# A change to a kernel

A Trainium2 kernel in Tile. Each change is traced through the code before it is run; then its result is given, and at the end why.

## The inputs

From the reference program:

~~~python
kernel_name = 'mk_xattn_ffn_d2_seqx_r8_c159d5'
~~~

The reference program's inputs, by name, type and shape:

~~~text
x: float32 [32, 64, 512]
ctx_4096: float32 [32, 64, 512]
mask_BxSxS2_ff1: float32 [32, 64, 64]
mask_1x1xSxS2_ff0: float32 [1, 1, 64, 64]
L0_xattn_wq: float32 [512, 4096]
L0_xattn_wk: float32 [512, 1024]
L0_xattn_wv: float32 [512, 1024]
L0_xattn_wo: float32 [4096, 512]
L0_ffn_qweight_gu: uint32 [64, 2752]
L0_ffn_qzeros_gu: uint32 [4, 344]
L0_ffn_scales_gu: float32 [4, 2752]
L0_ffn_g_idx_gu: int32 [512]
L0_ffn_qweight_down: uint32 [172, 512]
L0_ffn_qzeros_down: uint32 [10, 64]
L0_ffn_scales_down: float32 [10, 512]
L0_ffn_g_idx_down: int32 [1376]
L1_xattn_q_proj_w: float32 [4096, 512]
L1_xattn_k_proj_w: float32 [1024, 512]
L1_xattn_v_proj_w: float32 [1024, 512]
L1_xattn_o_proj_w: float32 [512, 4096]
L1_xattn_q_norm_w: float32 [128]
L1_xattn_k_norm_w: float32 [128]
L1_ffn_Wq: float32 [64, 512]
L1_ffn_Wr: float32 [48, 64]
L1_ffn_aux_keys: float32 [128, 64]
L1_ffn_aux_values: float32 [128, 512]
L1_ffn_Wvd: float32 [32, 512]
L1_ffn_Wvu: float32 [512, 32]
L1_ffn_Wu1: float32 [128, 512]
L1_ffn_bu1: float32 [128]
L1_ffn_Wu2: float32 [1, 128]
L1_ffn_bu2: float32 [1]
L1_ffn_gate_w1: float32 []
L1_ffn_gate_bias: float32 []
L1_ffn_log_rel: float32 [128]
~~~

## The kernel

This version passes the check below. Parts that the changes do not touch are left out, as marked.

~~~python
import math
from contextlib import ExitStack
import concourse.bass as bass
import concourse.tile as tile
from concourse import mybir
from concourse.masks import make_identity
from concourse._compat import with_exitstack
F32 = mybir.dt.float32
BF16 = mybir.dt.bfloat16
I32 = mybir.dt.int32
U32 = mybir.dt.uint32
U8 = mybir.dt.uint8
AF = mybir.ActivationFunctionType
ALU = mybir.AluOpType
AX = mybir.AxisListType
P = 128
D = 512
KT = D // P
S = 64
HD = 128
NKV = 8
GQ = 4
CH = 512
NB = CH // S
NH = NB // 4
KB = 32
KH = S // KB
TT = CH // P
HC = CH // 2
NBLK = 7
INTER = 1376
FG = 256
NSLOT = 128
BOT = 64
RDIM = 48
VB = 32
EPS = 1e-5
BIG = 3.0e38
@with_exitstack
def tile_xattn_ffn_2_layers(ctx: ExitStack, tc: tile.TileContext, a: dict, out: bass.AP):
    nc = tc.nc
    x_d = a["x"]
    NTOK = x_d.shape[0]
    NCH = NTOK // CH
    NT = NTOK // P
    const = ctx.enter_context(tc.tile_pool(name="const", bufs=1))
    xp = ctx.enter_context(tc.tile_pool(name="xp", bufs=1))
    wp = ctx.enter_context(tc.tile_pool(name="wp", bufs=2))
    ap_ = ctx.enter_context(tc.tile_pool(name="ap", bufs=2))
    sm = ctx.enter_context(tc.tile_pool(name="sm", bufs=2))
    psp = ctx.enter_context(tc.tile_pool(name="psp", bufs=6, space=bass.MemoryType.PSUM))
    def mm_tile(name):
        return psp.tile([P, CH], F32, tag="mm", name=name)
    def st_tile(name):
        return psp.tile([P, 2, CH], F32, tag="st", name=name, bufs=1)
    def m2_tile(name):
        return ap_.tile([P, CH], F32, tag="m2", name=name, bufs=4)
    def half_tile(name):
        return ap_.tile([P, CH], F32, tag="half", name=name, bufs=4)
    def q_tile(name):
        return ap_.tile([P, 4, CH], F32, tag="q", name=name, bufs=1)
    def o_tile(name):
        return ap_.tile([P, NBLK, 2, HC], F32, tag="o", name=name, bufs=1)
    def w_tile(name):
        return wp.tile([P, NBLK, 2, HC], F32, tag="w", name=name, bufs=2)
    def wkv_tile(name):
        return wp.tile([P, 2 * CH], F32, tag="wkv", name=name, bufs=1)
    def ctx_tile(name):
        return xp.tile([P, KT, CH], F32, tag="ctx", name=name, bufs=2)
    def tmp_tile(name):
        return ap_.tile([P, 2, CH], F32, tag="tmp", name=name)
    def sp_tile(name):
        return ap_.tile([P, 2, CH], F32, tag="sp", name=name, bufs=1)
    x_sb, xnT = [], []
    for c in range(NCH):
        x_sb.append(xp.tile([P, TT, D], F32, tag=f"x{c}", name=f"x{c}"))
        xnT.append(xp.tile([P, NBLK, 2, HC], F32, tag=f"xnT{c}", name=f"xnT{c}"))
    def load_x(c, q):
        for t in range(TT):
            q.dma_start(x_sb[c][:, t, :], x_d[(c * TT + t) * P : (c * TT + t + 1) * P, :])
    def load_ctx(c, name):
        t = ctx_tile(f"ctxT{name}")
        nc.sync.dma_start(
            t, a["ctxT"][:, c * CH : (c + 1) * CH].rearrange("(k p) t -> p k t", p=P)
        )
        return t
    load_x(0, nc.scalar)
    cosT = const.tile([P, KH, 4, KB], F32, tag="cosT", name="cosT")
    sinT = const.tile([P, KH, 4, KB], F32, tag="sinT", name="sinT")
    ident = const.tile([P, P], F32, tag="ident", name="ident")
    make_identity(nc, ident)
    nhalf = const.tile([P, 20], F32, tag="nhalf", name="nhalf")
    nc.gpsimd.memset(nhalf, -0.5)
    neg = const.tile([P, 2], F32, tag="neg", name="neg")
    nc.gpsimd.memset(neg[:, 0:1], -1.0e9 * math.sqrt(HD))
    nc.gpsimd.memset(neg[:, 1:2], -BIG)
    sh = const.tile([P, 1], I32, tag="sh", name="sh")
    nc.gpsimd.iota(sh, pattern=[[0, 1]], base=0, channel_multiplier=1)
    nc.vector.tensor_scalar(sh, sh, 7, 2, ALU.bitwise_and, ALU.logical_shift_left)
    minv = const.tile([P, NCH, NH * KH, S], U8, tag="minv", name="minv")
    mraw = {}
    def load_mask(c):
        w = NH * KH * S
        mraw[c] = m2_tile(f"mraw{c}")
        nc.sync.dma_start(mraw[c][:, 0:w], a["mask1"][:, c * w : (c + 1) * w])
    def mask_flags(c):
        w = NH * KH * S
        nc.vector.tensor_scalar(
            minv[:, c].rearrange("p f q -> p (f q)"), mraw[c][:, 0:w], 0.0, None, ALU.is_equal
        )
    mask0 = const.tile([P, KH, S], F32, tag="mask0", name="mask0")
    fold = const.tile([P, KB], F32, tag="fold", name="fold")
    nc.gpsimd.memset(fold, 0.0)
    for j in range(4):
        nc.vector.tensor_copy(fold[j * KB : (j + 1) * KB, :], ident[j * KB : (j + 1) * KB, j * KB : (j + 1) * KB])
    ones = const.tile([P, 1], F32, tag="ones", name="ones")
    nc.gpsimd.memset(ones, 1.0)
    wqk = const.tile([P, 2], F32, tag="wqk", name="wqk")
    def key_weight():
        nc.vector.scalar_tensor_tensor(
            wqk[:, 0:1], wqk[:, 0:1], math.sqrt(HD), wqk[:, 1:2], ALU.mult, ALU.mult
        )
    PRODUCTS = {1: (0, 0), 2: (1, 2), 3: (6, 3), 4: (3, 6), 5: (4, 4), 6: (5, 5), 7: (2, 1)}
    def left_sums(t, width=HC, engine=nc.gpsimd):
        b = [t[:, k, :, 0:width] for k in range(NBLK)]
        tt = engine.tensor_tensor
        tt(b[4], b[2], b[3], ALU.add)
        tt(b[5], b[4], b[0], ALU.subtract)
        tt(b[2], b[0], b[2], ALU.subtract)
        return tt(b[6], b[1], b[5], ALU.subtract).ins
    def right_sums(t):
        b = [t[:, k] for k in range(NBLK)]
        tt = nc.gpsimd.tensor_tensor
        tt(b[4], b[1], b[0], ALU.subtract)
        tt(b[5], b[3], b[4], ALU.subtract)
        tt(b[1], b[3], b[1], ALU.subtract)
        tt(b[6], b[2], b[5], ALU.subtract)
    def product(which, ps, left, right, widths=(P, P), first=True):
        l, r = PRODUCTS[which]
        pv = ps.rearrange("p (m n) -> p m n", m=2)
        for m, w in enumerate(widths):
            for k in range(2):
                nc.tensor.matmul(
                    pv[0:w, m, :],
                    left[:, l, k, m * P : m * P + w],
                    right[:, r, k, :],
                    start=(first and m == 0 and k == 0),
                    stop=(k == 1),
                    skip_group_check=True,
                )
    def quarters(n, left, right, done, widths=(P, P)):
        size = (slice(0, widths[0]), slice(0, len(widths) * HC))
        def mul(which, ps=None):
            new = ps is None
            if new:
                ps = mm_tile(f"P{which}_{n}")
            product(which, ps, left, right, widths, first=new)
            return ps
        def copy(which, ps):
            t = half_tile(f"h{which}_{n}")
            nc.scalar.copy(t[size], ps[size])
            return t
        x = mul(1)
        p1 = copy(1, x)
        done(0, 0, p1, mul(2))
        mul(6, x)
        u2 = copy(2, x)
        w = mul(5)
        p5 = copy(5, w)
        mul(3, w)
        done(0, 1, u2, w)
        mul(7, x)
        u3 = copy(3, x)
        done(1, 1, p5, x)
        done(1, 0, u3, mul(4))
    def rsqrt(dst, src):
        nc.gpsimd.tensor_tensor(dst, src, nhalf[:, : src.shape[-1]], ALU.pow)
    norms = {}
    def norm_stats(c, name):
        st = sm.tile([P, TT, 6], F32, tag="st", name=f"st{name}{c}")
        mv = sm.tile([P, TT, 2], F32, tag="mv", name=f"mv{name}{c}")
        ve = sm.tile([P, TT], F32, tag="ve", name=f"ve{name}{c}")
        rs = sm.tile([P, TT], F32, tag="rs", name=f"rs{name}{c}")
        for t in range(TT):
            nc.vector.bn_stats(st[:, t, :], x_sb[c][:, t, :])
            nc.vector.bn_aggr(mv[:, t, :], st[:, t, :])
        nc.vector.tensor_scalar(ve, mv[:, :, 1], EPS, None, ALU.add)
        rsqrt(rs, ve)
        norms[c] = mv, rs
    def norm_apply(c, name, each=None):
        mv, rs = norms[c]
        for t in range(TT):
            xn = m2_tile(f"xn{name}{c}_{t}")
            ins = nc.vector.tensor_scalar(
                xn, x_sb[c][:, t, :], mv[:, t, 0:1], rs[:, t : t + 1], ALU.subtract, ALU.mult
            )
            pt = mm_tile(f"xt{name}{c}_{t}")
            for k in range(KT):
                nc.tensor.transpose(
                    pt[:, k * P : (k + 1) * P], xn[:, k * P : (k + 1) * P], ident
                )
            at = (t % 2) * P
            nc.scalar.copy(
                xnT[c][:, t // 2 : 4 : 2, :, at : at + P],
                pt.rearrange("p (j k t) -> p j k t", j=2, k=2),
            )
            if each is not None:
                each(c, t, xn)
        if each is None:
            right_sums(xnT[c])
        return ins.ins
    def by_seq(t):
        return t.rearrange("p j t -> p (j t)").rearrange("p (b h q) -> p b h q", b=NB, h=GQ)
    def spread(name, cols):
        out = m2_tile(name)
        nc.vector.transpose(
            out.rearrange("p (g q) -> p g q", q=KB), cols.unsqueeze(2).to_broadcast([P, 16, KB])
        )
        return out
    def key_blocks(kT):
        return kT.rearrange("p (f e j k) -> p f e j k", f=NH, j=4, e=KH)
    class Attention:
        def __init__(self, layer):
            self.L = layer
            self.wq, self.wkv, self.wo = {}, {}, {}
            self.names = (
                ("L0_wq", "L0_wk", "L0_wv", "L0_wo")
                if layer == 0
                else ("L1_wqT", "L1_wkT", "L1_wvT", "L1_woT")
            )
        def load_in(self, g):
            self.load_kv(g)
            self.load_q(g)
        def load_q(self, g):
            w = w_tile(f"wq{self.L}_{g}")
            src = a[self.names[0]][:, g * GQ * HD : (g + 1) * GQ * HD].rearrange(
                "(j k p) (i n) -> i j p k n", j=2, p=P, i=2
            )
            for i in range(2):
                for j in range(2):
                    nc.sync.dma_start(w[:, 2 * i + j], src[i, j])
            self.wq[g] = w
        def load_kv(self, g):
            kv = wkv_tile(f"wkv{self.L}_{g}").rearrange("p (k j n) -> p k j n", k=KT, j=2)
            for j, n in enumerate(self.names[1:3]):
                nc.sync.dma_start(
                    kv[:, :, j, :],
                    a[n][:, g * HD : (g + 1) * HD].rearrange("(k p) n -> p k n", p=P),
                )
            self.wkv[g] = kv
        def load_out(self, g):
            w = w_tile(f"wo{self.L}_{g}")
            src = a[self.names[3]][g * GQ * HD : (g + 1) * GQ * HD, :].rearrange(
                "(j k p) (i n) -> j i p k n", j=2, p=P, i=2
            )
            for j in range(2):
                for i in range(2):
                    ins = nc.sync.dma_start(w[:, 2 * j + i], src[j, i])
            self.wo[g] = w
            self.loaded = ins.ins
        def project_k(self, g, c, ctxT):
            n = f"{self.L}_{g}_{c}"
            wkv = self.wkv[g]
            kT = ap_.tile([P, CH], F32, tag="kT", name=f"kT{n}", bufs=1)
            ps = mm_tile(f"pk{n}")
            for k in range(KT):
                nc.tensor.matmul(
                    ps, wkv[:, k, 0, :], ctxT[:, k, :], start=(k == 0), stop=(k == KT - 1)
                )
            if self.L == 0:
                self.rotate(
                    f"rk{n}",
                    ps,
                    lambda t: kT if t is None else t,
                    lambda t: t.rearrange("p (f w) -> p f w", f=NH),
                    lambda tab: tab.rearrange("p e j k -> p (e j k)")
                    .unsqueeze(1)
                    .to_broadcast([P, NH, 4 * S]),
                )
                return kT, None
            ksq = tmp_tile(f"ksq{n}")[:, 0, :]
            nc.scalar.activation(ksq, ps, AF.Square)
            nc.vector.tensor_scalar(kT, ps, wqk[:, 0:1], None, ALU.mult)
            return kT, ksq
        def project_v(self, g, c, ctxT):
            n = f"{self.L}_{g}_{c}"
            wkv = self.wkv[g]
            v = ap_.tile([P, TT, HD], F32, tag="v", name=f"v{n}")
            ps = mm_tile(f"pv{n}")
            for t in range(TT):
                for k in range(KT):
                    nc.tensor.matmul(
                        ps[:, t * HD : (t + 1) * HD],
                        ctxT[:, k, t * P : (t + 1) * P],
                        wkv[:, k, 1, :],
                        start=(k == 0),
                        stop=(k == KT - 1),
                    )
            nc.scalar.copy(v.rearrange("p t d -> p (t d)"), ps)
            return v
        def rotate(self, name, src, dst, view, over):
            t = tmp_tile(name)
            h = HD // 2
            for lo, hi in ((0, h), (h, HD)):
                nc.scalar.copy(t[lo:hi, 1], src[HD - hi : HD - lo])
            x = t[:, 0] if src.space == bass.MemoryType.PSUM else src
            nc.vector.tensor_tensor(view(x), view(src), over(cosT), ALU.mult)
            nc.vector.tensor_tensor(view(t[:, 1]), view(t[:, 1]), over(sinT), ALU.mult)
            nc.gpsimd.tensor_tensor(dst(None), dst(x), dst(t[:, 1]), ALU.add)
        def project_q(self, g, c):
# ... lines 311 to 316 left out
                def quarter(i, f, x, y):
                    nc.vector.tensor_tensor(x, x, y, ALU.add)
                    self.rotate(
                        f"rq{n}_{i}{f}",
                        x,
                        lambda t: qT[:, 4 * f : 4 * f + 4, 2 * i : 2 * i + 2, :]
                        if t is None
                        else t.rearrange("p (h j q) -> p j h q", h=2, j=4),
                        lambda t: t.rearrange("p (b e k) -> p b e k", e=KH, k=KB),
                        lambda tab: tab[:, :, 0].unsqueeze(1).to_broadcast([P, NB, KH, KB]),
                    )
            else:
                part = sm.tile([P, 2, NH, 2 * 4 * KH], F32, tag="part", name=f"part{n}")
                def quarter(i, f, x, y):
                    q = qT[:, 4 * f : 4 * f + 4, 2 * i : 2 * i + 2, :]
                    xv, yv = (t.rearrange("p (h j q) -> p j h q", h=2, j=4) for t in (x, y))
                    nc.vector.tensor_tensor(q, xv, yv, ALU.add)
                    q2 = m2_tile(f"q2{n}_{i}{f}")
                    nc.scalar.activation(
                        q2.rearrange("p (j h q) -> p j h q", j=4, h=2), q, AF.Square
                    )
                    nc.vector.tensor_reduce(
                        part[:, i, f], q2.rearrange("p (g q) -> p g q", q=KB), AX.X, ALU.add,
                        apply_transpose=True,
                    )
            quarters(n, self.wq[g], xnT[c], quarter)
            return qT, part
        def norms(self, g, c, ksq, part):
# ... lines 345 to 347 left out
            NQ, NK = NH * GQ * KH, NH * KH
            pm = mm_tile(f"pm{n}")
            for t in range(NK):
                nc.tensor.matmul(
                    pm[:, NQ + t : NQ + t + 1], ksq[:, t * P : (t + 1) * P], ones,
                    start=True, stop=True,
                )
            p6 = part.rearrange("p i f (j x) -> p j i f x", j=4)
            for j in range(4):
                nc.tensor.matmul(
                    pm[j * KB : (j + 1) * KB, 0:NQ].rearrange("p (f i x) -> p i f x", f=NH, i=2),
                    fold,
                    p6[:, j],
                    start=True,
                    stop=True,
                )
            qs = sm.tile([P, NQ + NK], F32, tag="qs", name=f"qs{n}")
            qr = sm.tile([P, NQ + NK], F32, tag="qr", name=f"qr{n}")
            nc.vector.tensor_scalar(qs, pm[:, 0 : NQ + NK], HD * EPS, None, ALU.add)
            rsqrt(qr, qs)
            return spread(f"rb{n}", qr[:, 0:NQ]), qr[:, NQ:]
        def scores(self, g, c, kT, qT):
# ... lines 370 to 373 left out
            for f in range(NH):
                for e in range(KH):
                    for j in range(4):
                        nc.tensor.matmul(
                            s5[j * KB : (j + 1) * KB, f, e],
                            kT[:, f, e, j],
                            qT[:, f * 4 + j].rearrange("p h q -> p (h q)"),
                            start=True,
                            stop=True,
                        )
            return st
        def softmax(self, g, c, st, scales):
            n = f"{self.L}_{g}_{c}"
            W = GQ * S
            s5 = st.rearrange("p f (e w) -> p f e w", e=KH)
            def per_query(t):
                return t.rearrange("p (f w) -> p f w", f=NH).unsqueeze(2).to_broadcast([P, NH, KH, W])
            s = sp_tile(f"s{n}")
            sv = s.rearrange("p f (e w) -> p f e w", e=KH)
            if self.L == 0:
                sh4 = [P, NH * KH, GQ, S]
                nc.vector.copy_predicated(
                    st.rearrange("p f (e h q) -> p (f e) h q", e=KH, h=GQ),
                    minv[:, c].unsqueeze(2).to_broadcast(sh4),
                    neg[:, 0:1].unsqueeze(2).unsqueeze(3).to_broadcast(sh4),
                )
                src = s5
                scale = 1.0 / math.sqrt(HD)
            else:
                rb, kr = scales
                for f in range(NH):
# ... lines 405 to 414 left out
                    sf = s[:, f].rearrange("p (e h q) -> p e h q", e=KH, h=GQ)
                    ins = nc.gpsimd.tensor_tensor(
                        sf, sf, mask0.unsqueeze(2).to_broadcast(sh4), ALU.add
                    )
                self.pooled = ins.ins
                src = sv
                scale = 1.0
            yield
            def over_keys(name, t, op):
                r = sm.tile([P, NH, KH, W // KB], F32, tag="r2", name=f"r2{name}")
                nc.vector.tensor_reduce(
                    r.rearrange("p f e g -> p (f e g)"),
                    t.rearrange("p f e (g q) -> p (f e g) q", q=KB),
                    AX.X,
                    op,
                    apply_transpose=True,
                )
                m = sm.tile([P, NH, W // KB], F32, tag="m1", name=f"m1{name}")
                nc.vector.tensor_tensor(m, r[:, :, 0], r[:, :, 1], op)
                return m.rearrange("p f g -> p (f g)")
            mx = over_keys(f"x{n}", src, ALU.max)
            yield
            nc.vector.tensor_tensor(sv, src, per_query(spread(f"mb{n}", mx)), ALU.subtract)
            sf = s.rearrange("p f w -> p (f w)")
            nc.scalar.activation(sf, sf, AF.Exp, scale=scale)
            yield
            sums = over_keys(f"s{n}", sv, ALU.add)
            nc.vector.reciprocal(sums, sums)
            ib = spread(f"ib{n}", sums)
            for f in range(NH):
                nc.gpsimd.tensor_tensor(
                    sv[:, f],
                    sv[:, f],
                    ib[:, f * W : (f + 1) * W].unsqueeze(1).to_broadcast([P, KH, W]),
                    ALU.mult,
                )
            yield sv
        def values(self, g, c, v, probs):
            n = f"{self.L}_{g}_{c}"
            v = v.rearrange("p (f e) d -> p f e d", f=NH)
            W = GQ * S
            oT = o_tile(f"oT{n}")
            o5 = oT[:, 0:4].rearrange("p b h (j q) -> p j (b h) q", j=4)
            po = [mm_tile(f"po{n}_{j}") for j in range(4)]
            for f in range(NH):
                for e in range(KH):
                    for j in range(4):
                        rows = slice(j * KB, (j + 1) * KB)
                        nc.tensor.matmul(
                            po[j][:, f * W : (f + 1) * W],
                            v[rows, f, e],
                            probs[rows, f, e],
                            start=(e == 0),
                            stop=(e == KH - 1),
                        )
            for j in range(4):
                ins = nc.scalar.copy(o5[:, j], po[j].rearrange("p (x q) -> p x q", q=S))
            self.copied = ins.ins
            return oT
        def out_product(self, g, c, oT, which, ps=None):
            new = ps is None
            if new:
                ps = mm_tile(f"O{which}_{self.L}_{g}_{c}")
            product(which, ps, oT, self.wo[g], first=new)
            return ps
        def out_add(self, c, rows, cols, ps, over=None):
            x = x_sb[c].rearrange("p (i t) (j w) -> p i t j w", i=2, j=2)
            dst = x[:, rows] if cols is None else x[:, :, :, cols] if rows is None else x[:, rows, :, cols]
            src = ps.rearrange("p (t w) -> p t w", t=2)
            if over is not None:
                src = src.unsqueeze(over).to_broadcast(dst.shape)
            self.added = nc.vector.tensor_tensor(dst, dst, src, ALU.add).ins
        def output_first(self, g, c, oT):
            x = self.out_product(g, c, oT, 1)
            self.out_add(c, 0, 0, x)
            self.out_add(c, 0, 0, self.out_product(g, c, oT, 2))
            return g, c, oT, x
        def output_rest(self, g, c, oT, x, pieces=None, middle=lambda: None):
            at = (0, 1, 2, 4) if self.L == 0 else (0, 2, 2, 4)
            result = []
            def behind(k):
                if pieces is not None:
                    for _ in range(at.count(k)):
                        result[:] = [next(pieces)]
            behind(0)
            z = self.out_product(g, c, oT, 4)
            behind(1)
            self.out_add(c, 1, 0, z)
            self.out_product(g, c, oT, 6, x)
            self.out_add(c, 0, 1, x)
            behind(2)
            middle()
            self.out_add(c, None, 1, self.out_product(g, c, oT, 5), 1)
            behind(3)
            self.out_add(c, 0, 1, self.out_product(g, c, oT, 3))
            behind(4)
            self.out_product(g, c, oT, 7, x)
            self.out_add(c, 1, None, x, 2)
            return result[0] if result else None
        def start(self):
            left_sums(self.wq[0], engine=nc.vector if self.L == 0 else nc.gpsimd)
            k = self.project_k(0, 0, self.ctx)
            self.v = self.project_v(0, 0, self.ctx)
            self.state = k, self.project_q(0, 0)
        def run(self, hooks, joined, after, between=lambda c: None, tail=lambda: None, late={}):
            steps = [(g, c) for g in range(NKV) for c in range(NCH)]
            def ctx_of(i):
                return load_ctx(steps[i][1], f"{self.L}_{steps[i][0]}_{steps[i][1]}")
# ... lines 523 to 527 left out
            st = self.scores(0, 0, kT, qT)
            for i, (g, c) in enumerate(steps):
                more = i + 1 < len(steps)
                if c == NCH - 1 and g + 1 < NKV:
                    self.load_kv(g + 1)
                for hook in hooks.get((g, c), ()):
                    hook()
                ctx_next = ctx_of(i + 2) if i + 2 < len(steps) else None
                if g == NKV - 1 and c > 1:
                    between(c - 2)
                pieces = self.softmax(g, c, st, scales)
                def middle():
                    if c == NCH - 1 and g + 1 < NKV:
                        with tc.issue_after(self.pooled):
                            left_sums(self.wq[g + 1])
                if before is not None:
                    probs = self.output_rest(*before, pieces, middle)
                    with tc.issue_after(self.added):
                        for hook in late.get((g, c), ()):
                            hook()
                else:
                    *_, probs = pieces
                if c == 0 and g > 0:
                    self.load_out(g)
                done = before is not None and before[0] == NKV - 1
                if done:
                    joined(before[1])
                if more:
                    kT, ksq = self.project_k(*steps[i + 1], ctxT)
                    if c == 0:
                        right_sums(self.wo[g])
                    qT, part = self.project_q(*steps[i + 1])
                    if c == NCH - 2 and g + 1 < NKV:
                        self.load_q(g + 1)
                else:
                    tail()
                if done:
                    after(before[1])
                oT = self.values(g, c, v, probs)
                if more:
                    scales = self.norms(*steps[i + 1], ksq, part)
                self.pooled = left_sums(oT)
                if more:
                    v = self.project_v(*steps[i + 1], ctxT)
# ... lines 572 to 578 left out
    R_GS, R_GZ, R_DS, R_DZ = 0, 32, 64, 96
    NG, NGD = a["scales_gu"].shape[0], a["scales_down"].shape[0]
    ffn = {}
    def ffn_constants():
        both = const.tile([P, 3 * INTER], BF16, tag="c8", name="szoh")
        sz, oh = both[:, 0 : 2 * INTER], both[:, 2 * INTER :]
        pidx = const.tile([P, 3], F32, tag="pidx", name="pidx")
        for base, cnt, parts in ((R_GS, NG, 3), (R_GZ, NG, 1), (R_DS, NGD, 3), (R_DZ, NGD, 1)):
            rows = slice(base, base + parts * cnt)
            idx, p1, p2 = (pidx[rows, k : k + 1] for k in range(3))
            nc.gpsimd.iota(
                idx,
                pattern=[[0, 1]],
                base=0,
                channel_multiplier=1,
                allow_small_or_imprecise_dtypes=True,
            )
            nc.vector.tensor_scalar(p1, idx, float(cnt), -1.0, ALU.is_ge, ALU.mult)
            nc.vector.tensor_scalar(p2, idx, float(2 * cnt), -1.0, ALU.is_ge, ALU.mult)
            for p_ in (p1, p2):
                nc.vector.scalar_tensor_tensor(idx, p_, float(cnt), idx, ALU.mult, ALU.add)
        for base, cnt, name in ((R_GS, NG, "scales_gu"), (R_DS, NGD, "scales_down")):
            rows = slice(base, base + 3 * cnt)
            _, p1, p2 = (pidx[rows, k : k + 1] for k in range(3))
            total = a[name].shape[1]
            for at in range(0, total, CH):
                w = min(CH, total - at)
                s = tmp_tile(f"{name}{at}")
                v, part = s[rows, 0, 0:w], s[:, 1, :].bitcast(BF16)[rows, 0:w]
                for k in range(3):
                    nc.sync.dma_start(
                        s[base + k * cnt : base + (k + 1) * cnt, 0, 0:w], a[name][:, at : at + w]
                    )
                for by in (p1, p2):
                    nc.vector.tensor_copy(part, v)
                    nc.vector.scalar_tensor_tensor(v, part, by, v, ALU.mult, ALU.add)
                nc.vector.tensor_copy(sz[rows, at : at + w], v)
                yield
        qz = m2_tile("qz").bitcast(U32)
        zi = m2_tile("zi").bitcast(U32)
        for base, cnt, name in ((R_GZ, NG, "qzeros_gu"), (R_DZ, NGD, "qzeros_down")):
            w = a[name].shape[1]
            rows = slice(base, base + cnt)
            nc.sync.dma_start(qz[rows, 0:w], a[name])
            zv = sz[rows, 0 : 8 * w].rearrange("p (w e) -> p w e", e=8)
            for e in range(8):
                nc.vector.tensor_scalar(
                    zi[rows, 0:w],
                    qz[rows, 0:w],
                    4 * e,
                    15,
                    ALU.logical_shift_right,
                    ALU.bitwise_and,
                )
                nc.vector.tensor_copy(zv[:, :, e], zi[rows, 0:w])
                if e % 2 == 1:
                    yield
# ... lines 636 to 640 left out
        ):
            rows = slice(base, base + parts * cnt)
            total = a[name].shape[1]
            for at in range(0, total, CH):
                w = min(CH, total - at)
                gt = tmp_tile(f"{name}{base}_{at}")
                gv, o = gt[rows, 0, 0:w].bitcast(I32), gt[rows, 1, 0:w]
                nc.sync.dma_start(
                    gv, a[name][0:1, at : at + w].to_broadcast([parts * cnt, w])
                )
                nc.vector.tensor_scalar(o, gv, 0.0, float(cnt), ALU.is_lt, ALU.mult)
                nc.vector.tensor_tensor(o, o, gv, ALU.add)
                nc.vector.tensor_scalar(o, o, 0.0, float(cnt - 1), ALU.max, ALU.min)
                nc.vector.tensor_scalar(
                    oh[rows, at : at + w], o, pidx[rows, 0:1], None, ALU.is_equal
                )
                yield
        ffn["sz"], ffn["oh"] = sz, oh
    groups = [(f, min(FG, INTER - f)) for f in range(0, INTER, FG)]
    wgu, wd = {}, {}
    def ffn_tiles(i):
        f0, fw = groups[i]
        return [(f, min(P, f0 + fw - f)) for f in range(f0, f0 + fw, P)]
    def ffn_load(i):
        f0, fw = groups[i]
        w = w_tile(f"wgu{i}")
        for k in range(KT):
            for j in range(2):
                nc.sync.dma_start(
                    w[:, 2 * j + k // 2, k % 2, 0:fw].bitcast(U32),
                    a["qweight_gu"][16 * k : 16 * k + 16, j * INTER + f0 : j * INTER + f0 + fw]
                    .unsqueeze(1)
                    .to_broadcast([16, 8, fw]),
                )
        wgu[i] = w
    def ffn_load_down(i):
        d = (
            q_tile(f"wd{i}")[:, 0:2]
            if i % 2 == 0
            else o_tile(f"wd{i}").rearrange("p b h w -> p b (h w)")[:, 0:2]
        )
        for t, (f, w_) in enumerate(ffn_tiles(i)):
            nc.sync.dma_start(
                d[0:w_, t, :].bitcast(U32),
                a["qweight_down"][f // 8 : (f + w_) // 8, :]
                .unsqueeze(1)
                .to_broadcast([w_ // 8, 8, D]),
            )
        wd[i] = d
    def dequant(w, sc_ps, z_ps):
        wi = w.bitcast(U32)
        nc.vector.scalar_tensor_tensor(w, wi, 1.0, z_ps, ALU.subtract, ALU.subtract)
        nc.vector.tensor_tensor(w, w, sc_ps, ALU.mult)
    def nibbles(w, rows):
        wi = w.bitcast(U32)
        nc.vector.tensor_scalar(
            wi, wi, sh[0:rows, :].bitcast(U32), 15, ALU.logical_shift_right, ALU.bitwise_and
        )
    def ffn_dequant(i, what=None):
        f0, fw = groups[i]
        sz, oh = ffn["sz"], ffn["oh"]
        w, d = wgu[i], wd[i]
        for k in range(KT) if what is None else {0: (0, 1), 1: (2, 3)}.get(what, ()):
            wk = w[:, k // 2 : 4 : 2, k % 2, 0:fw]
            nibbles(wk, P)
            pp = [mm_tile(f"pgz{i}_{k}_{side}") for side in range(2)]
            for side, rows in enumerate((slice(R_GS, R_GS + 3 * NG), slice(R_GZ, R_GZ + NG))):
                nc.tensor.matmul(
                    pp[side][:, 0 : 2 * fw],
                    oh[rows, k * P : (k + 1) * P],
                    sz[rows, :].rearrange("p (j f) -> p j f", j=2)[:, :, f0 : f0 + fw],
                    start=True,
                    stop=True,
                )
            pv = [x[:, 0 : 2 * fw].rearrange("p (j f) -> p j f", j=2) for x in pp]
            dequant(wk, pv[0], pv[1])
        if what in (None, 1):
            left_sums(w, fw)
        for t, (f, w_) in enumerate(ffn_tiles(i)) if what in (None, 2) else ():
            nibbles(d[0:w_, t, :], w_)
            pp = [mm_tile(f"pdz{i}_{t}_{side}") for side in range(2)]
            for side, rows in enumerate((slice(R_DS, R_DS + 3 * NGD), slice(R_DZ, R_DZ + NGD))):
                nc.tensor.matmul(
                    pp[side][0:w_, :], oh[rows, f : f + w_], sz[rows, 0:D], start=True, stop=True
                )
            dequant(d[0:w_, t, :], pp[0][0:w_, :], pp[1][0:w_, :])
    def ffn_up(i, c):
        hT = tmp_tile(f"hT{i}_{c}")
        widths = [w_ for _, w_ in ffn_tiles(i)]
        size = (slice(0, widths[0]), slice(0, len(widths) * HC))
        def quarter(j, half, x, y):
            x, y = x[size], y[size]
            nc.vector.tensor_tensor(x, x, y, ALU.add)
            h = hT[0 : widths[0], 0 : len(widths), half * HC : (half + 1) * HC]
            xv = x.rearrange("p (t w) -> p t w", w=HC)
            if j == 0:
                nc.scalar.activation(xv, xv, AF.Silu)
                held[half] = xv
            else:
                nc.gpsimd.tensor_tensor(h, held[half], xv, ALU.mult)
        held = {}
        quarters(f"{i}_{c}", wgu[i], xnT[c], quarter, widths)
        return hT
    def ffn_down(i, c, hT):
        tiles = ffn_tiles(i)
        for tk in range(TT):
            p = mm_tile(f"pd{i}_{c}_{tk}")
            for t, (f, w_) in enumerate(tiles):
                nc.tensor.matmul(
                    p,
                    hT[0:w_, t, tk * P : (tk + 1) * P],
                    wd[i][0:w_, t, :],
                    start=(t == 0),
                    stop=(t == len(tiles) - 1),
                )
            nc.vector.tensor_tensor(x_sb[c][:, tk, :], x_sb[c][:, tk, :], p, ALU.add)
    def ffn_run(hooks, joined, last):
        steps = [(i, c) for i in range(len(groups)) for c in range(NCH)]
        pending = None
        def down():
            ffn_down(*pending)
            if pending[0] == len(groups) - 1:
                joined(pending[1])
        for i, c in steps:
            hT = ffn_up(i, c)
            for hook in hooks.get((i, c), ()):
                hook()
            if pending is not None:
                down()
            pending = (i, c, hT)
            if c == 0 and i + 1 < len(groups):
                ffn_load(i + 1)
                ffn_load_down(i + 1)
            if c > 0 and i + 1 < len(groups):
                ffn_dequant(i + 1, c - 1)
        last()
        down()
    mem = {}
    def mem_constants(behind):
        fc = const.tile([P, KT * (BOT + P) + D + 3 * NSLOT + 5], F32, tag="c8", name="fc")
        tp = ctx_tile("memtmp").rearrange("p a b -> p (a b)")
        at = [0, 0]
        def carve(which, rows, width):
            src = (fc, tp)[which]
            s = src[0:rows, at[which] : at[which] + width]
            at[which] += width
            return s
        q = nc.sync
# ... lines 789 to 803 left out
        with tc.issue_after(behind):
            q.dma_start(mem["wq"], a["WqT"].rearrange("(k p) n -> p k n", p=P))
            q.dma_start(mem["wu1"], a["Wu1T"].rearrange("(k p) n -> p k n", p=P))
            q.dma_start(mem["lr"], a["log_rel"].to_broadcast([P, NSLOT]))
            q.dma_start(mem["wu2"], a["Wu2T"])
            q.dma_start(mem["bu1"], a["bu1"])
            q.dma_start(mem["gw"], a["gate_w1"].to_broadcast([P, 1]))
            q.dma_start(mem["gb"], a["gate_bias"].to_broadcast([P, 1]))
            q.dma_start(mem["bu2"], a["bu2"].to_broadcast([P, 1]))
            q.dma_start(keys, a["keysT"])
            q.dma_start(wr, a["Wr"])
# ... lines 815 to 817 left out
            q.dma_start(wvu, a["WvuT"])
        p = mm_tile("prk")
        nc.tensor.matmul(p[0:RDIM, 0:NSLOT], wrT, keys, start=True, stop=True)
        nc.vector.tensor_copy(rk, p[0:RDIM, 0:NSLOT])
        p = mm_tile("pm2")
        nc.tensor.matmul(p[0:BOT, 0:NSLOT], wr, rk, start=True, stop=True)
        nc.vector.tensor_copy(mem["m2"][:, 0:NSLOT], p[0:BOT, 0:NSLOT])
        nc.vector.tensor_copy(mem["m2"][:, NSLOT : 2 * NSLOT], keys)
        p = mm_tile("pv2")
        for k in range(KT):
            nc.tensor.matmul(
                p[0:VB, 0:NSLOT], wvd[:, k, :], valT[:, k, :], start=(k == 0), stop=(k == KT - 1)
            )
        nc.vector.tensor_copy(v2, p[0:VB, 0:NSLOT])
        p = mm_tile("pv3")
        nc.tensor.matmul(p, v2, wvu, start=True, stop=True)
        nc.vector.tensor_copy(mem["v3"], p)
        mem["vst"] = const.tile([P, NT, 2], F32, tag="vst", name="vst")
        mem["lrn"] = const.tile([P, NT], F32, tag="lrn", name="lrn")
        mem["sums"] = const.tile([P, NT], F32, tag="msums", name="msums")
    def mem_each(c, t, xn):
        g = c * TT + t
        st = sm.tile([P, 6], F32, tag="st2", name=f"st2_{g}")
        nc.vector.bn_stats(st, xn)
        nc.vector.bn_aggr(mem["vst"][:, g, :], st)
        nc.gpsimd.tensor_tensor(x_sb[c][:, t, :], x_sb[c][:, t, :], xn, ALU.add)
    def blocks(c, k):
        return xnT[c][:, k].rearrange("p h w -> p (h w)")
    def mem_weights(c, behind=lambda: None):
        def project(ps, w):
            for half in range(2):
                for k in range(KT):
                    nc.tensor.matmul(
                        ps[:, half * HC : (half + 1) * HC],
                        w[:, k, :],
                        xnT[c][:, 2 * (k // 2) + half, k % 2, :],
                        start=(k == 0),
                        stop=(k == KT - 1),
                    )
        py = mm_tile(f"pqy_{c}")
        project(py[0:BOT], mem["wq"])
        qy = m2_tile(f"qy{c}")
        nc.vector.tensor_copy(qy[0:BOT, :], py[0:BOT, :])
        p = mm_tile(f"pu1_{c}")
        project(p, mem["wu1"])
        behind()
        pr = st_tile(f"pr{c}").rearrange("p j (t n) -> p (j t) n", t=2)
        for t in range(TT):
            nc.tensor.matmul(
                pr[:, t, :], qy[0:BOT, t * P : (t + 1) * P], mem["m2"], start=True, stop=True
            )
        gT = m2_tile(f"gT{c}")
        nc.scalar.activation(gT, p, AF.Gelu_apprx_tanh, bias=mem["bu1"])
        pl = mm_tile(f"pl{c}")
        for t in range(TT):
            nc.tensor.matmul(
                pl[:, t : t + 1], gT[:, t * P : (t + 1) * P], mem["wu2"], start=True, stop=True
            )
        nc.vector.tensor_copy(mem["lrn"][:, c * TT : (c + 1) * TT], pl[:, 0:TT])
        bc = [P, TT, NSLOT]
        lr = mem["lr"].unsqueeze(1).to_broadcast(bc)
        r, rr, att = (blocks(c, k).rearrange("p (t n) -> p t n", t=TT) for k in (4, 5, 6))
        nc.vector.scalar_tensor_tensor(
            r, pr[:, :, 0:NSLOT], 1.0 / math.sqrt(RDIM), lr, ALU.mult, ALU.add
        )
        nc.vector.scalar_tensor_tensor(
            att, pr[:, :, NSLOT : 2 * NSLOT], 1.0 / math.sqrt(BOT), lr, ALU.mult, ALU.add
        )
        top = sm.tile([P, TT, 8], F32, tag="top", name=f"top{c}")
# ... lines 887 to 889 left out
        left = sm.tile([P, TT, NSLOT], U8, tag="left", name=f"left{c}", bufs=1)
# ... lines 891 to 895 left out
    def mem_softmax(c, behind=None):
# ... lines 897 to 900 left out
        mx = sm.tile([P, TT], F32, tag="mx", name=f"mmx{c}")
# ... lines 902 to 921 left out
    def g_tile(n, w):
        return sm.tile([P, w], F32, tag=f"g_{n}", name=f"g_{n}", bufs=1)
    def mem_mean():
        ones = m2_tile("ones")[:, 0:P]
        nc.gpsimd.memset(ones, 1.0)
        lv, rec = g_tile("lv", NT), g_tile("rec", 1)
        nc.scalar.activation(lv, mem["vst"][:, :, 1], AF.Ln, bias=1.0)
        p = mm_tile("plv")
        nc.tensor.matmul(p[:, 0:NT], ones, lv, start=True, stop=True)
        nc.vector.tensor_reduce(rec, p[:, 0:NT], AX.X, ALU.add)
        nc.vector.tensor_scalar(rec, rec, 1.0 / NTOK, 1e-6, ALU.mult, ALU.add)
        nc.vector.reciprocal(rec, rec)
        mem["lv"], mem["rec"] = lv, rec
    def mem_gate(name, c0, c1):
        cols = slice(c0 * TT, c1 * TT)
        u, sg, gate = (g_tile(f"{n}{name}", (c1 - c0) * TT) for n in ("u", "sg", "gate"))
        def sigmoid(src):
            nc.scalar.activation(sg, src, AF.Exp, scale=-1.0)
            nc.vector.tensor_scalar(sg, sg, 1.0, None, ALU.add)
            nc.vector.reciprocal(sg, sg)
# ... lines 942 to 989 left out
    first = norm_apply(0, "a")
    att0.start()
    def behind_first(c):
        with tc.issue_after(first):
            mask_flags(c)
            if c == 0:
                key_weight()
            if c < last:
                load_mask(c + 1)
                norm_stats(c + 1, "a")
                norm_apply(c + 1, "a")
# ... lines 1001 to 1011 left out
    def load_second():
        att1.load_in(0)
        att1.ctx = load_ctx(0, "second")
        att1.load_out(0)
# ... lines 1016 to 1038 left out
def kernel(**inputs):
# ... lines 1040 to 1043 left out
    B, S_, D_ = i["x"].shape
# ... lines 1045 to 1048 left out
    def tables(t):
        keys = np.broadcast_to(t.reshape(-1, KH, 1, KB), (HD, KH, 4, KB))
        return keys.reshape(HD, KH, 4, KB)
# ... lines 1052 to 1100 left out
    for name, arr in arrays.items():
        arr = np.ascontiguousarray(arr)
        feeds[f"in_{name}"] = arr
        aps[name] = nc.dram_tensor(
            f"in_{name}", arr.shape, mybir.dt.from_np(arr.dtype), kind="ExternalInput"
        ).ap()
    out = nc.dram_tensor("out_0", (B * S_, D_), F32, kind="ExternalOutput").ap()
# ... lines 1108 to 1112 left out
~~~

## The check

Each version is built for the chip and then run in the instruction-level simulator with its race detector on. The run must end, and the outputs must be finite and agree with the reference within bounds. A version can fail by a data race, a semaphore race, a deadlock, NaN or inf, wrong values, a read of memory that it has not written, or a refusal by the build. The simulator fills memory that was never written with NaN and refuses most reads of bytes that still belong to an earlier tile. Tile gives a tile its slot at its first write; tiles of one tag take their slots in the order in which the code first writes them, while other ready work may be reordered; a deadlock over slots is found when the kernel is built.

## Change 1, to the kernel above

~~~diff
--- before.py
+++ after.py
@@ -139,13 +139,13 @@
         l, r = PRODUCTS[which]
         pv = ps.rearrange("p (m n) -> p m n", m=2)
         for m, w in enumerate(widths):
-            for k in range(2):
+            for k in range(left.shape[2]):
                 nc.tensor.matmul(
                     pv[0:w, m, :],
                     left[:, l, k, m * P : m * P + w],
                     right[:, r, k, :],
                     start=(first and m == 0 and k == 0),
-                    stop=(k == 1),
+                    stop=(k == left.shape[2] - 1),
                     skip_group_check=True,
                 )
     def quarters(n, left, right, done, widths=(P, P)):
@@ -173,6 +173,13 @@
         u3 = copy(3, x)
         done(1, 1, p5, x)
         done(1, 0, u3, mul(4))
+    def join(c, rows, cols, ps, over=None):
+        x = x_sb[c].rearrange("p (i t) (j w) -> p i t j w", i=2, j=2)
+        dst = x[:, rows] if cols is None else x[:, :, :, cols] if rows is None else x[:, rows, :, cols]
+        src = ps.rearrange("p (t w) -> p t w", t=2)
+        if over is not None:
+            src = src.unsqueeze(over).to_broadcast(dst.shape)
+        return nc.vector.tensor_tensor(dst, dst, src, ALU.add).ins
     def rsqrt(dst, src):
         nc.gpsimd.tensor_tensor(dst, src, nhalf[:, : src.shape[-1]], ALU.pow)
     norms = {}
@@ -478,12 +485,7 @@
             product(which, ps, oT, self.wo[g], first=new)
             return ps
         def out_add(self, c, rows, cols, ps, over=None):
-            x = x_sb[c].rearrange("p (i t) (j w) -> p i t j w", i=2, j=2)
-            dst = x[:, rows] if cols is None else x[:, :, :, cols] if rows is None else x[:, rows, :, cols]
-            src = ps.rearrange("p (t w) -> p t w", t=2)
-            if over is not None:
-                src = src.unsqueeze(over).to_broadcast(dst.shape)
-            self.added = nc.vector.tensor_tensor(dst, dst, src, ALU.add).ins
+            self.added = join(c, rows, cols, ps, over)
         def output_first(self, g, c, oT):
             x = self.out_product(g, c, oT, 1)
             self.out_add(c, 0, 0, x)
@@ -674,17 +676,19 @@
                 )
         wgu[i] = w
     def ffn_load_down(i):
-        d = (
-            q_tile(f"wd{i}")[:, 0:2]
+        home = (
+            q_tile(f"wd{i}").rearrange("p a w -> p (a w)")
             if i % 2 == 0
-            else o_tile(f"wd{i}").rearrange("p b h w -> p b (h w)")[:, 0:2]
+            else o_tile(f"wd{i}").rearrange("p b h w -> p (b h w)")
         )
+        d = home[:, 0 : NBLK * HC].rearrange("p (b k w) -> p b k w", b=NBLK, k=1)
         for t, (f, w_) in enumerate(ffn_tiles(i)):
             nc.sync.dma_start(
-                d[0:w_, t, :].bitcast(U32),
+                d[0:w_, 2 * t : 2 * t + 2, 0, :].bitcast(U32),
                 a["qweight_down"][f // 8 : (f + w_) // 8, :]
                 .unsqueeze(1)
-                .to_broadcast([w_ // 8, 8, D]),
+                .to_broadcast([w_ // 8, 8, D])
+                .rearrange("r e (j w) -> r e j w", j=2),
             )
         wd[i] = d
     def dequant(w, sc_ps, z_ps):
@@ -717,21 +721,28 @@
         if what in (None, 1):
             left_sums(w, fw)
         for t, (f, w_) in enumerate(ffn_tiles(i)) if what in (None, 2) else ():
-            nibbles(d[0:w_, t, :], w_)
+            dt = d[0:w_, 2 * t : 2 * t + 2, 0, :]
+            nibbles(dt, w_)
             pp = [mm_tile(f"pdz{i}_{t}_{side}") for side in range(2)]
             for side, rows in enumerate((slice(R_DS, R_DS + 3 * NGD), slice(R_DZ, R_DZ + NGD))):
                 nc.tensor.matmul(
                     pp[side][0:w_, :], oh[rows, f : f + w_], sz[rows, 0:D], start=True, stop=True
                 )
-            dequant(d[0:w_, t, :], pp[0][0:w_, :], pp[1][0:w_, :])
+            dequant(dt, *(x[0:w_, :].rearrange("p (j w) -> p j w", j=2) for x in pp))
+        if what in (None, 2) and fw == FG:
+            right_sums(d)
     def ffn_up(i, c):
-        hT = tmp_tile(f"hT{i}_{c}")
+        if len(ffn_tiles(i)) == 2:
+            hT = ctx_tile(f"hT{i}_{c}").rearrange("p a b -> p (a b)")[:, 0 : NBLK * HC]
+        else:
+            hT = tmp_tile(f"hT{i}_{c}").rearrange("p a b -> p (a b)")
+        hT = hT.rearrange("p (b k w) -> p b k w", k=1, w=HC)
         widths = [w_ for _, w_ in ffn_tiles(i)]
         size = (slice(0, widths[0]), slice(0, len(widths) * HC))
         def quarter(j, half, x, y):
             x, y = x[size], y[size]
             nc.vector.tensor_tensor(x, x, y, ALU.add)
-            h = hT[0 : widths[0], 0 : len(widths), half * HC : (half + 1) * HC]
+            h = hT[0 : widths[0], 2 * half : 2 * half + len(widths), 0, :]
             xv = x.rearrange("p (t w) -> p t w", w=HC)
             if j == 0:
                 nc.scalar.activation(xv, xv, AF.Silu)
@@ -740,19 +751,39 @@
                 nc.gpsimd.tensor_tensor(h, held[half], xv, ALU.mult)
         held = {}
         quarters(f"{i}_{c}", wgu[i], xnT[c], quarter, widths)
+        if len(widths) == 2:
+            left_sums(hT)
         return hT
     def ffn_down(i, c, hT):
         tiles = ffn_tiles(i)
+        if len(tiles) == 2:
+            def mul(which, ps=None):
+                new = ps is None
+                if new:
+                    ps = mm_tile(f"D{which}_{i}_{c}")
+                product(which, ps, hT, wd[i], first=new)
+                return ps
+            x = mul(1)
+            join(c, 0, 0, x)
+            join(c, 0, 0, mul(2))
+            join(c, 1, 0, mul(4))
+            mul(6, x)
+            join(c, 0, 1, x)
+            join(c, None, 1, mul(5), 1)
+            join(c, 0, 1, mul(3))
+            mul(7, x)
+            join(c, 1, None, x, 2)
+            return
+        w_ = tiles[0][1]
         for tk in range(TT):
             p = mm_tile(f"pd{i}_{c}_{tk}")
-            for t, (f, w_) in enumerate(tiles):
-                nc.tensor.matmul(
-                    p,
-                    hT[0:w_, t, tk * P : (tk + 1) * P],
-                    wd[i][0:w_, t, :],
-                    start=(t == 0),
-                    stop=(t == len(tiles) - 1),
-                )
+            nc.tensor.matmul(
+                p.rearrange("p (j w) -> p j w", j=2),
+                hT[0:w_, tk - tk % 2, 0, (tk % 2) * P : (tk % 2 + 1) * P],
+                wd[i][0:w_, 0:2, 0, :],
+                start=True,
+                stop=True,
+            )
             nc.vector.tensor_tensor(x_sb[c][:, tk, :], x_sb[c][:, tk, :], p, ALU.add)
     def ffn_run(hooks, joined, last):
         steps = [(i, c) for i in range(len(groups)) for c in range(NCH)]
~~~

### Trace

1. Hunks in diff order.
 - `product`: the k loop runs over `left.shape[2]`, and `stop` follows it. Touches PSUM tag "mm".
 - `join`: new function holding the former body of `out_add`; `out_add` calls it.
 - `ffn_load_down`: tags "q" and "o" are viewed as 7 blocks of [1, 256]; the DMA has a new destination and a split source.
 - `ffn_dequant`: 3-D views of the down weight, plus `right_sums(d)` for full groups.
 - `ffn_up`: hT moves from tag "tmp" to tag "ctx" (bufs=2) for two-tile groups, with a block layout and `left_sums(hT)`.
 - `ffn_down`: seven block products for full groups, one matmul per token tile for the narrow group.

2. `product` for existing callers. `wgu`, `wq` and `oT` come from [P, 7, 2, 256] tiles, so `left.shape[2]` is 2 and `stop` is k == 1 as before. For hT it is 1. First trip: m=0, k=0 starts and clears the bank's bits on all four quadrants. Then m=1 has start False and writes columns 256..511, whose bits are clear, so it overwrites, which is the rule the Trainium skill gives on its PSUM page. One start per bank, no stale addition. Closed by `start=(first and m == 0 and k == 0)`.

3. `join` against `out_add`. Both use the same view, shapes and instruction. `self.added = join(...)` still receives `.ins`, because `join` returns it. `x_sb` is in the enclosing scope. Identical.

4. Sizes. "q" holds 4*512 = 2048 floats, "o" holds 7*2*256 = 3584, "ctx" holds 2048. The views need 7*256 = 1792, which fits all three. The narrow hT takes 2*512 = 1024 floats, exactly four blocks of 256. No tag grows.

5. The weight DMA. For t=0 the destination is blocks 0:2, shape [128, 2, 256]; for t=1 it is blocks 2:4. The source is [16, 8, 512] split to [16, 8, 2, 256]. Is element order kept? Destination row 8r+e takes packed row r, halves j=0,1 into adjacent blocks, so each partition still receives 512 contiguous words. The `.rearrange` after `.to_broadcast` only splits the last dim, of unit step. The narrow group has 96 rows from 12 source rows, and f=1280 gives rows 160:172. Partitions move only in dim 0 of the destination. Legal.

6. Dequantisation. `dt` is [w_, 2, 256]; `nibbles` applies a [w_,1] scalar. PSUM [w_, 512] is split as (j w), matching. Does `dequant` read two PSUM tensors in one instruction? No: the first op takes `wi` and `z_ps`, the second `w` and `sc_ps`. Closed.
 `right_sums(d)` runs for fw == 256, where t=0 and t=1 have written blocks 0..3 on all 128 partitions. It writes 4, 5, 6 and rewrites 1, all in SBUF on GpSimd. The narrow group skips it, so its unwritten rows are not read.

7. Are block meanings right? In the up product, left blocks are 2*j + contraction half and right blocks are 2*contraction half + token half, so `done(j, half, ...)` carries token half `half`, with m as FFN tile t. The write goes to `hT[..., 2 * half : 2 * half + 2, 0, :]`: block = 2*token half + t. In the down product t is the contraction half, which agrees with oT's layout (b = 2f + head pair). The weight is block 2*t + column half, as `wo`'s 2*j + i. The partition is the inner 128 of the contraction on both sides. Consistent.

8. The combination. Call the input blocks A0..A3 and B0..B3 before the sums.
 Left: A4=A2+A3, A5=A4-A0, A2'=A0-A2, A6=A1-A5. Right: B4=B1-B0, B5=B3-B4, B1'=B3-B1, B6=B2-B5.
 P1=A0B0, P2=A1B2, P6=A5B5, P5=A4B4, P3=A6B3, P7=A2'B1', P4=A3B6.
 Joins: (0,0) gets P1+P2. (0,1) gets P1+P6, P5, P3. (1,0) gets P4 and P1+P6+P7. (1,1) gets P5 and P1+P6+P7.
 Check (0,0): A0B0+A1B2, correct. Check (0,1): P1+P6+P5 has A0B0 + (A4-A0)B5 + A4B4 = A0B0 + A4B3 - A0B5, and with A6B3 = (A1-A4+A0)B3 gives A0B0 + A0B3 - A0(B3-B1+B0) + A1B3 = A0B1+A1B3, correct.
 The order matches `output_first` plus `output_rest`: 4, 6 into x, 5, 3, 7 into x. `mul(4)` prints +P4, and B6 = B2-B5 carries that sign.

9. PSUM use of the down step. x stays live from `mul(1)` to the last join while P2, P4, P5 and P3 take further slots: at most five at once against bufs=6, and each is freed by its own join. `mul(6, x)` writes after the join that reads x, and `mul(7, x)` after the second; Tile orders these accesses to one bank. `first=new` is False for both, so they add on bits set by P1. No collision or stale bit.

10. Narrow group, fw = 1376-1280 = 96. `h` is hT[0:96, 0:1, 0, :] for half 0 and 2:3 for half 1. In `ffn_down`, tk=0,1 read block 0 and tk=2,3 read block 2, at columns 0 or 128. All were written. rhs [96, 2, 256] goes to output [128, 2, 256], one bank. `left_sums` is not called. Blocks 1 and 3 are never read.

11. Full hT: does `left_sums(hT)` read before writes? Calls (1,1) and (1,0) write blocks 2:4 and 0:2 before it; (0,0) and (0,1) only fill `held`. All four blocks are written on 128 partitions.

12. Slots of "ctx". At step (i,c), hT(i,c) is written while hT(i,c-1) is pending: two slots. hT(i,c-2) was read by `down()` inside step (i,c-1), before hT(i,c)'s first write in code order. The attention's ctx tiles are read before the FFN steps. No cycle there.

13. `memtmp` shares "ctx". Could it wait on a pending hT whose D products come later in "mm" order? At a hook in group 4 that would be a cycle, since both slots are held and `prk` is ordered before them. The hook placement is left out. However `fc` shares "c8" (bufs=1) with `szoh`, read by `ffn_dequant(5, ...)` up to the end of (4,3) (three pieces for c=1..3, so four chunks are needed at least). With `fc` placed after that, memtmp comes at (5,0) or later, where hT is a "tmp" tile and of the hT tiles only (4,last) can still hold a ctx slot. The hT tiles then leave one slot free. The printed lines show no cycle.

14. Slots "q" and "o". wd[i+1] takes the home of wd[i-1]. `ffn_load_down(i + 1)` at c=0 follows `down()` of (i-1, last). The new right sums come at dequant time, before any (i+1) down product. Closed.

15. Weighing. No fault follows from the printed lines. The riskiest new access is hT in the two "ctx" slots beside `memtmp`; `hT = tmp_tile(...)` for the narrow group and the shared "c8" tag keep them apart. Extra fp32 rounding from the block sums is of the kind the attention output already carries. The forecast is a pass.

Verdict before the run: it passes the check (chance of passing: 86 in 100).

### Result

The version passed the check. It also gave the right result on a Trainium2 chip.

## Why change 1 passed

A near version deadlocked:

~~~text
DeadlockException: Deadlock detected!
Tile wgu1_7584 (needed by I-7585, InstDMACopy from kernel.py::671) is waiting for a slot of tag 'w' of pool 'wp' (bufs=2); all of that tag's slots are held by wgu0_7289, wo0_7_6610.
Tile wkv1_1_10587 (needed by I-10588, InstDMACopy from kernel.py::253) is waiting for a slot of tag 'wkv' of pool 'wp' (bufs=1); all of that tag's slots are held by wkv1_0_9449.
Tile oT0_7_3_7448 (needed by I-7469, InstTensorCopy from kernel.py::478) is waiting for a slot of tag 'o' of pool 'ap' (bufs=1); all of that tag's slots are held by wd_7359.
If the tiles on a line above must be live at the same time, raise bufs= for their tag or give some of them another tag.
[cut]
~~~

From that version to this one:

~~~diff
--- before.py
+++ after.py
@@ -677,9 +677,10 @@
         wgu[i] = w
     def ffn_load_down(i):
-        if i == 0:
-            wd["home"] = o_tile("wd").rearrange("p b h w -> p (b h w)")
-        d = wd["home"][:, (i % 2) * NBLK * HC : (i % 2 + 1) * NBLK * HC].rearrange(
-            "p (b k w) -> p b k w", b=NBLK, k=1
+        home = (
+            q_tile(f"wd{i}").rearrange("p a w -> p (a w)")
+            if i % 2 == 0
+            else o_tile(f"wd{i}").rearrange("p b h w -> p (b h w)")
         )
+        d = home[:, 0 : NBLK * HC].rearrange("p (b k w) -> p b k w", b=NBLK, k=1)
         for t, (f, w_) in enumerate(ffn_tiles(i)):
             nc.sync.dma_start(
~~~

The easiest place to break was the slot hand-over from attention to FFN. `o_tile` has `bufs=1`, and `values` must still put the last layer-0 attention output, `oT0_7_3`, in it.

The near version kept all down weights in one "o" tile, `wd["home"] = o_tile("wd")`, whose two halves of 1792 floats fill its 3584. That tile is held from its first load to the last FFN down product. Its message says so: `oT0_7_3_7448` waits for tag 'o', held by `wd_7359`. The closing edges are likely: the FFN's down products need tokens that this attention output updates, and `wo0_7_6610` keeps its 'w' slot for the output products of that `oT`, so `wgu1_7584` waits too.

The passing version keeps the old homes: `q_tile(f"wd{i}")` for even groups, `o_tile(f"wd{i}")` for odd. `wd0` takes "q", and `wd1` enters "o" only from `ffn_load_down(i + 1)` in `ffn_run`. Each tile is released after its own group, and seven blocks, 1792 floats, fit the 2048 of "q". The call for group 0 is left out, but this change leaves its home tag alone.

The deciding rule, from the task's Tile facts and the message: a slot is taken at first write and a `bufs=1` tag serves one live tile. The block algebra also holds.

The trace in hindsight. The forecast was right. Step 8's algebra, recomputed, holds, with step 7's block meanings. Step 14 covers only `wd[i+1]` against `wd[i-1]`; it never follows "q" to `wd0`, or "o" from `oT0_7_3` to `wd1`; the hand-over of "o" is the one the near version broke. Step 13 guesses where `fc` and `memtmp` are written, and step 15 leans on that. Step 12 does not consider `load_ctx(0, "second")`, which also takes a "ctx" slot at a call left out. The pass shows that the two "ctx" slots suffice in this build, and the chip result confirms the values there.

To carry over. When a change re-homes weights in a `bufs=1` tag shared with an earlier phase, check that the earlier phase's last tile is written and read before the new tile's first write, and how long the new tile is held.
